# A change to a kernel

A Trainium2 kernel in raw Bass. Each change is traced through the code before it is run; then its result is given, and at the end why.

## The inputs

From the reference program:

~~~python
kernel_name = 'mk_xattn_seq_d1_seqx_r8_5d478d'
_drawn_inputs = setup_inputs
def setup_inputs(seed: int=0):
    np.random.seed(seed)
    _w = jnp.asarray
    def _rec_inputs():
        import jax
        import jax.numpy as jnp
        _rk = jax.random.key(seed)
        x = -0.0002928 + 1 * jax.random.normal(jax.random.fold_in(_rk, 1), (1, 1024, 128), jnp.float32)
        _lenS = 1024 - jax.random.randint(jax.random.fold_in(_rk, 7), (1,), 0, max(1, 1024 // 4) + 1, jnp.int32)
        _lenS2 = 6404 - jax.random.randint(jax.random.fold_in(_rk, 8), (1,), 0, max(1, 6404 // 4) + 1, jnp.int32)
        _ctx_1024P = jax.random.normal(jax.random.fold_in(_rk, 11), (1, 16, 128), jnp.float32)
        _ctx_1024c = jax.random.dirichlet(jax.random.fold_in(_rk, 511), 0.3 * jnp.ones((16,), jnp.float32), (1, 6404))
        _ctx_1024t = jnp.einsum('bsk,bkd->bsd', _ctx_1024c, _ctx_1024P)
        _ctx_1024t = _ctx_1024t * jax.lax.rsqrt(jnp.mean(jnp.square(_ctx_1024t)) + 1e-12) * 0.953939
        ctx_1024 = -1.39393e-06 + 0.999914 * (_ctx_1024t + 0.3 * jax.random.normal(jax.random.fold_in(_rk, 611), (1, 6404, 128), jnp.float32))
        return (x, ctx_1024)
    x, ctx_1024 = _rec_inputs()
    def _L0_xattn_setup():
        import jax, jax.numpy as jnp
        import numpy as np
        N_HEADS, D_MODEL, D_K, D_V = (16, 128, 64, 64)
        B, S = (2, 256)
        key = jax.random.key(seed)
        k = jax.random.split(key, 7)
        s = 1.0 / np.sqrt(D_MODEL)
        return {'input_Q': jax.random.normal(k[0], (B, S, D_MODEL), jnp.float32), 'input_K': jax.random.normal(k[1], (B, S, D_MODEL), jnp.float32), 'input_V': jax.random.normal(k[2], (B, S, D_MODEL), jnp.float32), 'W_Q': jax.random.normal(k[3], (D_MODEL, N_HEADS * D_K), jnp.float32) * s, 'W_K': jax.random.normal(k[4], (D_MODEL, N_HEADS * D_K), jnp.float32) * s, 'W_V': jax.random.normal(k[5], (D_MODEL, N_HEADS * D_V), jnp.float32) * s, 'W_O': jax.random.normal(k[6], (N_HEADS * D_V, D_MODEL), jnp.float32) * s}
    _L0_xattn_all = _L0_xattn_setup()
    _L0_xattn_in = {k: v for k, v in _L0_xattn_all.items() if k in ('W_Q', 'W_K', 'W_V', 'W_O')}
    del _L0_xattn_all
    return {'x': x, 'ctx_1024': ctx_1024, 'L0_xattn_W_Q': _L0_xattn_in['W_Q'], 'L0_xattn_W_K': _L0_xattn_in['W_K'], 'L0_xattn_W_V': _L0_xattn_in['W_V'], 'L0_xattn_W_O': _L0_xattn_in['W_O']}
def setup_inputs(seed=0):
    import zlib
    import numpy as np
    out = dict(_drawn_inputs(seed))
    spreads = {}
    factors = {}
    for name, (base, spread) in spreads.items():
        noise = np.random.default_rng([zlib.crc32(name.encode()), seed]).standard_normal(out[name].shape)
        drawn = base * np.exp(spread * noise) if base else spread * noise
        out[name] = jnp.asarray(drawn.astype(out[name].dtype))
    for name, factor in factors.items():
        out[name] = (out[name] * factor).astype(out[name].dtype)
    return out
~~~

## The kernel

This version passes the check below. Parts that the changes do not touch are left out, as marked.

~~~python
import concourse.bass as bass
from concourse import mybir
from contextlib import ExitStack
F32 = mybir.dt.float32
I32 = mybir.dt.int32
ALU = mybir.AluOpType
ACT = mybir.ActivationFunctionType
AX = mybir.AxisListType
def cross_attention_kernel(nc: bass.Bass, xT: bass.AP, x: bass.AP, ctxT: bass.AP, w_q: bass.AP,
                           w_k: bass.AP, w_v: bass.AP, w_o: bass.AP, out: bass.AP):
    D, NQ = xT.shape
    NK = ctxT.shape[1]
    HD = w_q.shape[1]
    DH = 64
    PAIRS = HD // (2 * DH)
    SCALE = float(DH) ** -0.5
    P = 128
    QH = 512
    NQH = NQ // QH
    QT = NQ // P
    PASSES = PAIRS * NQH
    CHUNKS = -(-NK // P)
    LAST_KEYS = NK - (CHUNKS - 1) * P
    FULL_CHUNKS = NK // P
    UNITS = PASSES * FULL_CHUNKS + 1
    LEFT = LAST_KEYS
    LEFT_AT = FULL_CHUNKS * P
    LEFT_ROWS = 2 * PAIRS * LEFT
    LEFT_STEP, LEFT_EXP_STEP = 40, 27
    LEFT_WORK = {15: "kl", 17: "vl", 19: "wt", 21: "gl", 23: "sl", 25: "vw"}
    Y_LEFT_STEP = 30
    LEFT_KINDS = ("kl", "vl", "wt", "gl", "sl", "vw", "yl")
    GROUPS = ((0, 1), (2, 3), (4, 5), (6,), (7,))
    EARLY_GROUPS = 2
    BLOCK = 4
    BK = BLOCK * P
    FULL_BLOCKS = NK // BK
    TAIL_KEYS = NK - FULL_BLOCKS * BK
    TAIL_CHUNKS = CHUNKS - FULL_BLOCKS * BLOCK
    TAIL_COLS = TAIL_CHUNKS * P
    BLOCKS = FULL_BLOCKS + 1
    KEY_COLS = CHUNKS * P
    TAIL_AT = FULL_BLOCKS * BK
    AHEAD = 2
    RING = 4
    EPS = 1e-5
    WARM_UP = 4
    SUM_MOST, SUM_LEAST = 1e20, 1e-20
    SQ = 32
    QUADS = P // SQ
    SQUARES = 2 * QH // SQ
    TURN_STEP, FOLD_STEP, INV_STEP = 2, 4, 9
    assert NQH == 2 and BLOCKS == 13 and TAIL_CHUNKS == 3 and QT == 8
    assert CHUNKS == FULL_CHUNKS + 1 and LEFT_ROWS == DH
    def chunks_of(t):
        return CHUNKS if t == PASSES - 1 else FULL_CHUNKS
    def place(u):
        t = min(u // FULL_CHUNKS, PASSES - 1)
        return t, u - t * FULL_CHUNKS
    def work_at(t, c):
        pair, h = t // 2, t % 2
        if t == 0 and c in LEFT_WORK:
            return (LEFT_WORK[c], 0, 0)
        if t == PASSES - 1 and c == Y_LEFT_STEP:
            return ("yl", 0, 0)
        if h == 0:
            if t == 0 and c in (0, 1, 7):
                return {0: ("k", 0, 1), 1: ("v", 0, 1), 7: ("q", 0, 1)}[c]
            at = c - 2 if t == 0 else c
            if at >= 0 and at % 4 == 0 and at // 4 + 2 < BLOCKS:
                return ("k", pair, at // 4 + 2)
            if at >= 2 and at % 4 == 2 and at // 4 + 2 < BLOCKS:
                return ("v", pair, at // 4 + 2)
        elif pair + 1 < PAIRS and c in (0, 36, 38, 40, 42, 44):
            n = (0, 36, 38, 40, 42, 44).index(c)
            return (("q", "q", "k", "v", "k", "v")[n], pair + 1, (0, 1, 0, 0, 1, 1)[n])
        return None
    FIRST = [("a", 0, 0), ("q", 0, 0), ("k", 0, 0), ("v", 0, 0)]
    WHOLE = FIRST[:2]
    COUNT = {}
    for found in FIRST + [work_at(t, c) for t in range(PASSES) for c in range(CHUNKS)] + [("d", PASSES - 1, 0)]:
        if found is not None:
            COUNT[found] = len(COUNT) + 1
    ctx = ExitStack()
    with ctx:
        def sb(name, shape, dt=F32):
            return ctx.enter_context(nc.sbuf_tensor(name, shape, dt))
        def pb(name, shape):
            return ctx.enter_context(nc.psum_tensor(name, shape, F32))
        def sem(name):
            return ctx.enter_context(nc.semaphore(name))
# ... lines 92 to 95 left out
        wk_sb = sb("wk_sb", [P, HD])
        wv_sb = sb("wv_sb", [P, HD])
        ctx_all = sb("ctx_all", [P, KEY_COLS])
        k_all = sb("k_all", [P, KEY_COLS])
        v_all = sb("v_all", [P, CHUNKS, 2 * DH])
# ... lines 101 to 111 left out
        inv_dram = nc.dram_tensor("inv_dram", [PASSES, 2 * QH], F32, kind="Internal").ap()
# ... lines 113 to 131 left out
        use_general = sb("use_general", [1, 1], I32)
        wq_turned = y
        g_row = k_all[:, 0:KEY_COLS]
        g_w = sb("g_w", [P, 3, 2 * DH])
        g_q = sb("g_q", [P, P])
        g_k = sb("g_k", [P, BK])
        g_v = sb("g_v", [P, 2 * DH])
        g_p = sb("g_p", [P, P])
        g_pT = sb("g_pT", [P, P])
        g_acc = sb("g_acc", [P, P])
        g_max = sb("g_max", [P, 1])
        g_bias = sb("g_bias", [P, 1])
        g_sum = sb("g_sum", [P, 1])
# ... lines 145 to 147 left out
        o_ps = pb("o_ps", [P, 2, QH])
        w_ps = pb("w_ps", [P, 2, QH])
# ... lines 150 to 154 left out
        chunk_loaded = sem("chunk_loaded")
        ctx_loaded = [sem(f"ctx_loaded{i}") for i in range(BLOCKS)]
        first_w_loaded = {kind: sem(f"first_w{kind}_loaded") for kind in "kqv"}
        rest_w_loaded = sem("rest_w_loaded")
        zeros_ready = sem("zeros_ready")
        consts_ready = sem("consts_ready")
        work_done = sem("work_done")
        first_copied = sem("first_copied")
        work_ready = sem("work_ready")
# ... lines 164 to 178 left out
        inv_written = sem("inv_written")
        inv_loaded = sem("inv_loaded")
        limits_done = sem("limits_done")
        left_zeroed = sem("left_zeroed")
        v_left_ready = sem("v_left_ready")
        left_ready = sem("left_ready")
        left_loaded = sem("left_loaded")
# ... lines 186 to 199 left out
        identity_ready = sem("identity_ready")
# ... lines 201 to 219 left out
        def part(n):
            return slice(n * DH, (n + 1) * DH)
# ... lines 222 to 225 left out
        def spread(buf, head):
            return buf.rearrange("p (n h k) -> p n h k", h=2, k=LEFT)[:, :, head, :]
        def spread_wide(head):
            return v_wide[part(head), :].rearrange("p (n m) -> p n m", n=PAIRS)[:, :, head * LEFT:(head + 1) * LEFT]
        def banks_of(found):
            if found == FIRST[0]:
                return [s_ps[:, 1, 0:QH], s_ps[:, 1, 0:QH]]
            if found in (FIRST[1], FIRST[3]):
                return [o_ps[:, 0, :], o_ps[:, 1, :]]
            return [w_ps[:, 0, :], w_ps[:, 1, :]]
        def first_key(found):
            return P if found == FIRST[2] else 0
        def pieces_of(found):
            one, two = banks_of(found)
            if found == FIRST[0]:
                return one[part(0), 0:P], k_all[part(0), 0:P], two[part(1), 0:P], k_all[part(1), 0:P]
            w = QH // 2
            return one[:, 0:w], q_sb[:, 0, 0:w], two[:, 0:w], q_sb[:, 0, w:QH]
        def target_of(found):
            kind, at, b = found
            if kind == "a":
                return k_all[:, 0:P], P
            if kind == "k":
                skip = first_key(found)
                return k_all[:, b * BK + skip:b * BK + cols_in(b, at)], cols_in(b, at) - skip
            if kind == "v":
                n = cols_in(b, at) // P
                return v_all[:, b * BLOCK:b * BLOCK + n, :].rearrange("p n d -> p (n d)"), cols_in(b, at)
            if kind == "q":
                return q_sb[:, at % 2, b * QH:(b + 1) * QH], QH
            return inv_sum[:, :], QH
        G_CHUNKS_TAIL = TAIL_CHUNKS
        TAIL_SLOT = FULL_BLOCKS
        G_BLOCKS = BLOCKS
        G_TAKES = G_BLOCKS + CHUNKS
# ... lines 261 to 271 left out
        def g_nothing(*_):
            pass
# ... lines 274 to 281 left out
        def _(sp):
# ... lines 283 to 297 left out
            def load_left(t):
                pair, h = t // 2, t % 2
                if t == 0:
                    sp.wait_ge(left_ready, 1)
                else:
                    sp.wait_ge(left_added, t)
                for head in range(2):
                    row = h * DH + (2 * pair + head) * LEFT
                    sp.dma_start(left_rows[:, head * QH:(head + 1) * QH], p_left[row:row + LEFT, :]).then_inc(left_loaded, 16)
            load_left(0)
            sp.wait_ge(left_zeroed, 2)
            for t in range(PASSES - 1):
                sp.wait_ge(quad_sums_ready, t + 1)
                for i in range(QUADS):
                    sp.dma_start(quad_rows[:, i, :], quad_sums[i * SQ:(i + 1) * SQ, :]).then_inc(quad_rows_loaded, 16)
                sp.wait_ge(inv_lines_ready, t + 1)
                sp.dma_start(inv_dram[t, :].rearrange("(j a) -> j a", a=SQ), inv_lines[:, :]).then_inc(inv_written, 16)
                sp.wait_ge(inv_written, 16 * (t + 1))
                if t > 0:
# ... lines 317 to 323 left out
                                 .partition_broadcast(LEFT)).then_inc(inv_left_loaded, 16)
                if t + 1 < PASSES - 1:
                    load_left(t + 1)
            def general():
                def load_weights(pair):
                    sp.wait_ge(g_taken, G_TAKES * 2 * QT * pair + 1)
                    for n, w in enumerate((w_q, w_k, w_v)):
                        sp.dma_start(g_w[:, n, :], w[:, bass.ds(pair * 2 * DH, 2 * DH)]).then_inc(g_w_loaded, 16)
                def load_blocks(pair, t, head, n):
                    for taken, step in ((0, 1), (G_BLOCKS, BLOCK)):
                        with sp.Fori(0, FULL_BLOCKS) as b:
                            sp.wait_ge(g_taken, G_TAKES * n + b * step + taken + 1)
                            sp.dma_start(ctx_all[:, 0:BK], ctxT[:, bass.ds(b * BK, BK)]).then_inc(g_ctx_loaded, 16)
                g_loops(sp, load_weights, g_nothing, load_blocks)
# ... lines 338 to 354 left out
        def _(pool):
# ... lines 356 to 360 left out
                                    base=0, pattern=[[-1, P]], channel_multiplier=1).then_inc(identity_ready, 1)
            nc.gpsimd.memset(v_wide[:, :], 0.0).then_inc(left_zeroed, 1)
            nc.gpsimd.memset(inv_left[:, :], 1.0).then_inc(left_zeroed, 1)
            for t in range(PASSES - 1):
                pair, h = t // 2, t % 2
                pool.wait_ge(o_a_ready, t + 1)
                pool.wait_ge(o_b_ready, t + 1)
                nc.gpsimd.tensor_tensor(out=o_b[:, :], in0=o_a[:, :], in1=o_b[:, :], op=ALU.add).then_inc(o_added, 1)
                pool.wait_ge(o_added, t + 1)
                pool.wait_ge(inv_loaded, 32 * (t + 1))
                nc.gpsimd.tensor_tensor(out=attn[:, pair, h * QH:(h + 1) * QH], in0=o_b[:, :], in1=inv_sum[:, :],
                                        op=ALU.mult).then_inc(norm_done, 1)
            pool.wait_ge(left_loaded, 32 * (PASSES - 1))
            pool.wait_ge(inv_left_loaded, 32 * (PASSES - 1))
            nc.gpsimd.tensor_tensor(out=p_left[:, :], in0=p_left[:, :], in1=inv_left[:, :],
                                    op=ALU.mult).then_inc(left_norm_done, 1)
        @block.tensor
        def _(pe):
            def scores(u):
                t, c = place(u)
                pair, h = t // 2, t % 2
                if u >= 2:
                    pe.wait_ge(probs_ready, u - 1)
                if u == 0:
                    pe.wait_ge(work_ready, COUNT["q", 0, 0])
                    pe.wait_ge(first_copied, COUNT["q", 0, 0])
                if c == 0 and u > 0:
                    pe.wait_ge(work_ready, COUNT["q", pair, h])
                if u == 1:
                    pe.wait_ge(work_ready, COUNT["k", 0, 0])
                if u > 0 and c % BLOCK == 0 and h == 0:
                    pe.wait_ge(work_ready, COUNT["k", pair, c // BLOCK])
                for half in range(2):
                    for head in range(2):
                        last = nc.tensor.matmul(s_ps[part(half), u % 2, head * QH:(head + 1) * QH],
# ... lines 396 to 398 left out
            def product(u):
                t, c = place(u)
                if c == 0 and t > 0:
                    pe.wait_ge(o_a_ready, t)
                    pe.wait_ge(o_b_ready, t)
                if c % BLOCK == 0 and t % 2 == 0:
                    pe.wait_ge(work_ready, COUNT["v", t // 2, c // BLOCK])
                pe.wait_ge(probs_ready, u + 1)
                for rows in range(2):
                    for head in range(2):
                        last = nc.tensor.matmul(o_ps[part(head), rows, :], v_all[part(rows), c, part(head)],
                                                probs[part(rows), u % RING, head * QH:(head + 1) * QH],
                                                start=(c == 0), stop=(c == chunks_of(t) - 1))
                last.then_inc(pv_done, 1)
            def work(found):
# ... lines 414 to 428 left out
                    return
                if found == FIRST[3]:
                    pe.wait_ge(first_copied, COUNT["q", 0, 0])
                    pe.wait_ge(work_ready, COUNT["q", 0, 0])
                if found not in FIRST:
                    pe.wait_ge(work_ready, COUNT[found] - 1)
                if kind in "kqv":
                    if at == 0:
                        pe.wait_ge(first_w_loaded[kind], 16)
# ... lines 438 to 457 left out
                for rows in range(2):
                    for head in range(2):
# ... lines 460 to 468 left out
                        n = target_of(found)[1]
                        last = nc.tensor.matmul(banks[rows][part(head), 0:n], weights, moving, start=True, stop=True)
                last.then_inc(work_done, 1)
            def left_work(found):
                kind = found[0]
                pe.wait_ge(work_ready, COUNT[found] - 1)
                pe.wait_ge(rest_w_loaded, 48)
                if kind in ("kl", "vl"):
                    pe.wait_ge(ctx_loaded[FULL_BLOCKS], 16)
                    w_sb = wk_sb if kind == "kl" else wv_sb
                    for pair in range(PAIRS):
                        for rows in range(2):
                            for head in range(2):
                                at = pair * P + head * DH
                                last = nc.tensor.matmul(w_ps[part(head), rows, pair * LEFT:(pair + 1) * LEFT],
                                                        w_sb[part(rows), at:at + DH], ctx_all[part(rows), LEFT_AT:NK],
                                                        start=True, stop=True)
                elif kind == "wt":
                    pe.wait_ge(identity_ready, 2)
                    for pair in range(PAIRS):
                        for rows in range(2):
                            for head in range(2):
                                at = pair * P + head * DH
                                last = nc.tensor.matmul(w_ps[part(head), rows, pair * DH:(pair + 1) * DH],
                                                        wq_sb[part(rows), at:at + DH], identity[part(rows), part(rows)],
                                                        start=True, stop=True)
                elif kind == "gl":
                    for pair in range(PAIRS):
                        for head in range(2):
                            for half in range(2):
                                last = nc.tensor.matmul(w_ps[part(half), head, pair * LEFT:(pair + 1) * LEFT],
                                                        wq_turned[part(head), pair, part(half)],
                                                        k_left[part(head), pair * LEFT:(pair + 1) * LEFT],
                                                        start=True, stop=True)
                elif kind == "sl":
                    for h in range(NQH):
                        pe.wait_ge(x_loaded[h], 16)
                    for rows in range(2):
                        for h in range(NQH):
                            last = nc.tensor.matmul(w_ps[part(h), rows, :], g_left[part(rows), :],
                                                    xT_sb[part(rows), h * QH:(h + 1) * QH], start=True, stop=True)
                elif kind == "yl":
                    pe.wait_ge(left_norm_done, 1)
                    for j in range(QT // 2):
                        for h in range(NQH):
                            for half in range(2):
                                at = j * P + half * DH
                                last = nc.tensor.matmul(w_ps[part(half), h, j * D:(j + 1) * D],
                                                        p_left[part(h), at:at + DH], vw_left[part(h), :],
                                                        start=True, stop=True)
                else:
                    pe.wait_ge(xres_loaded, 32)
                    for pair in range(PAIRS):
                        for rows in range(2):
                            for h in range(NQH):
                                if 2 * pair + h < PASSES - 1:
                                    last = nc.tensor.matmul(w_ps[part(h), rows, 0:D],
                                                            v_wide[part(rows), pair * LEFT_ROWS:(pair + 1) * LEFT_ROWS],
                                                            wo_sb[part(rows), pair, :], start=(pair == 0),
                                                            stop=(2 * (pair + 1) + h >= PASSES - 1))
                last.then_inc(work_done, 1)
# ... lines 530 to 538 left out
            for u in range(UNITS):
                if u + AHEAD < UNITS:
                    scores(u + AHEAD)
                found = work_at(*place(u))
                if found is not None and found[0] in LEFT_KINDS:
                    left_work(found)
                elif found is not None:
                    work(found)
                product(u)
            work(("d", PASSES - 1, 0))
            def project_output(t, pairs):
                for pair in pairs:
                    last = nc.tensor.matmul(y_ps[t], attn[:, pair, t * P:(t + 1) * P], wo_sb[:, pair, :],
                                            start=(pair == 0), stop=(pair == PAIRS - 1))
                return last
# ... lines 554 to 560 left out
            pe.wait_ge(last_norm_done, 1)
            project_output(4, [PAIRS - 1]).then_inc(y_done, 1)
            project_output(5, range(PAIRS)).then_inc(y_done, 1)
            pe.wait_ge(work_ready, COUNT["d", PASSES - 1, 0])
            project_output(6, range(PAIRS)).then_inc(y_done, 1)
            pe.wait_ge(y_taken, 2)
            pe.wait_ge(exact_ready, 1)
# ... lines 568 to 610 left out
        def _(act):
            def exps(u):
                if u >= RING:
                    act.wait_ge(pv_done, u - RING + 1)
                    act.wait_ge(sums_done, u - RING + 1)
                act.wait_ge(scores_ready, u + 1)
                nc.scalar.activation(probs[:, u % RING, :], s_ps[:, u % 2, :], ACT.Exp, scale=SCALE).then_inc(probs_ready, 1)
            def copy_first(found):
                mine, target, _, _ = pieces_of(found)
                act.wait_ge(work_done, COUNT[found])
                nc.scalar.activation(target, mine, ACT.Copy).then_inc(first_copied, 1)
            act.dma_start(wq_sb[:, 0:2 * DH], w_q[:, 0:2 * DH]).then_inc(first_w_loaded["q"], 16)
            act.dma_start(xT_sb[:, 0:QH], xT[:, 0:QH]).then_inc(x_loaded[0], 16)
            for found in WHOLE:
                copy_first(found)
            exps(0)
            exps(1)
            for u in range(UNITS):
                t, c = place(u)
                if u + AHEAD < UNITS:
                    exps(u + AHEAD)
                if t == 0 and c == LEFT_EXP_STEP:
                    act.wait_ge(work_ready, COUNT["sl", 0, 0])
                    nc.scalar.activation(p_left[:, :], p_left[:, :], ACT.Exp, scale=SCALE).then_inc(left_ready, 1)
                if c == chunks_of(t) - 1:
                    act.wait_ge(pv_done, u + 1)
# ... lines 637 to 639 left out
            def general():
                def head_of_tile(pair, t, head, n):
                    def copy_k(b, slot):
                        cols = TAIL_COLS if slot == TAIL_SLOT else BK
                        act.wait_ge(g_k_done, G_BLOCKS * n + b + 1)
                        nc.scalar.activation(g_k[:, 0:cols], kq_ps[:, 0:cols], ACT.Copy).then_inc(g_k_ready, 1)
                    g_blocks(act, copy_k)
                    act.wait_ge(g_row_step, 5 * n + 2)
                    nc.scalar.activation(g_row[:, 0:NK], g_row[:, 0:NK], ACT.Exp, bias=g_bias[:, 0:1], scale=SCALE,
                                         accum_out=g_sum[:, 0:1]).then_inc(g_exp_done, 1)
                    def copy_vp(b, slot):
                        for m in range(G_CHUNKS_TAIL if slot == TAIL_SLOT else BLOCK):
                            act.wait_ge(g_vp_done, CHUNKS * n + BLOCK * b + m + 1)
                            nc.scalar.activation(g_v[:, :], v_ps[:, 0:2 * DH], ACT.Copy)
                            nc.scalar.activation(g_pT[:, :], kq_ps[:, 0:P], ACT.Copy).then_inc(g_vp_ready, 1)
                    g_blocks(act, copy_vp)
                g_loops(act, g_nothing, g_nothing, head_of_tile)
# ... lines 657 to 670 left out
        def _(dve):
# ... lines 672 to 674 left out
            def add_banks(target, banks):
                return nc.vector.tensor_reduce(out=target, in_=banks.rearrange("p r n -> p n r"), axis=AX.X, op=ALU.add)
            def take(found):
                target, n = target_of(found)
                if found[0] == "d":
                    dve.wait_ge(norm_done, found[1])
                dve.wait_ge(work_done, COUNT[found])
                if found in WHOLE:
                    _, _, mine, target = pieces_of(found)
                    nc.vector.tensor_copy(target, mine).then_inc(work_ready, 1)
                    return
                banks = o_ps if found == FIRST[3] else w_ps
                add_banks(target, banks[:, :, 0:n]).then_inc(work_ready, 1)
            def add_sums(u):
                t, c = place(u)
                rows = LAST_KEYS if c == FULL_CHUNKS else P
                dve.wait_ge(probs_ready, u + 1)
                if c == 0:
                    nc.vector.tensor_copy(sums[:, t % 2, :], probs[:, u % RING, :]).then_inc(sums_done, 1)
                else:
                    dve.wait_ge(sums_done, u)
                    if t < PASSES - 1 and c == LEFT_STEP + AHEAD + 1:
                        dve.wait_ge(left_added, t + 1)
                    nc.vector.tensor_tensor(out=sums[0:rows, t % 2, :], in0=sums[0:rows, t % 2, :],
                                            in1=probs[0:rows, u % RING, :], op=ALU.add).then_inc(sums_done, 1)
# ... lines 700 to 762 left out
            for u in range(UNITS):
# ... lines 764 to 769 left out
                found = work_at(t, c)
                if found is not None and found[0] in LEFT_KINDS:
                    take_left(found)
                elif found is not None:
                    take(found)
                if u + AHEAD < UNITS:
                    add_sums(u + AHEAD)
# ... lines 777 to 786 left out
            dve.wait_ge(pv_done, UNITS)
            nc.vector.tensor_tensor(out=o_a[:, :], in0=o_a[:, :], in1=o_ps[:, 1, :], op=ALU.add).then_inc(o_added, 1)
            take(("d", last, 0))
            dve.wait_ge(work_ready, COUNT["d", last, 0])
            nc.vector.reciprocal(inv_sum[:, :], inv_sum[:, :]).then_inc(inv_ready, 1)
            dve.wait_ge(o_added, PASSES)
            dve.wait_ge(inv_ready, 1)
# ... lines 794 to 818 left out
                        nc.vector.tensor_scalar(out=y[:, t, :], in0=y[:, t, :], scalar1=mean_var[:, t, 0:1],
                                                scalar2=rstd[:, t:t + 1], op0=ALU.subtract,
                                                op1=ALU.mult).then_inc(ln_done, 1)
            dve.wait_ge(work_ready, COUNT["yl", 0, 0])
            layer_norm(0, (0, 1))
            for n in range(2):
                nc.vector.tensor_reduce(out=limits[:, n, last:PASSES], in_=inv_sum[:, :], axis=AX.X,
# ... lines 826 to 887 left out
def kernel(**inputs):
# ... lines 889 to 904 left out
    args = [nc.dram_tensor(n, a.shape, mb.dt.from_np(a.dtype), kind="ExternalInput").ap() for n, a in arrays.items()]
    out = nc.dram_tensor("out_0", x.shape, mb.dt.from_np(x.dtype), kind="ExternalOutput").ap()
# ... lines 907 to 910 left out
~~~

## The check

Each version is built for the chip and then run in the instruction-level simulator with its race detector on. The run must end, and the outputs must be finite and agree with the reference within bounds. A version can fail by a data race, a semaphore race, a deadlock, NaN or inf, wrong values, a read of memory that it has not written, or a refusal by the build. The simulator fills memory that was never written with NaN and refuses most reads of bytes that still belong to an earlier tile.

## Change 1, to the kernel above

~~~diff
--- before.py
+++ after.py
@@ -50,6 +50,11 @@
     QUADS = P // SQ
     SQUARES = 2 * QH // SQ
     TURN_STEP, FOLD_STEP, INV_STEP = 2, 4, 9
+    NEXT_STEPS = (0, 36, 38, 39, 40, 42, 43, 44)
+    KEY_OF = ((3, 2, 0, 1), (1, 0, 2, 3))
+    NORM_STEP, W_FORMS_STEP = 13, 20
+    LEFT_BEHIND = 7
+    FORM_COLS = 2 * 3 * P
     assert NQH == 2 and BLOCKS == 13 and TAIL_CHUNKS == 3 and QT == 8
     assert CHUNKS == FULL_CHUNKS + 1 and LEFT_ROWS == DH
     def chunks_of(t):
@@ -57,6 +62,14 @@
     def place(u):
         t = min(u // FULL_CHUNKS, PASSES - 1)
         return t, u - t * FULL_CHUNKS
+    def by_seven(pair, b):
+        return pair > 0 and 0 <= b < FULL_BLOCKS
+    def seven_index(pair, b):
+        return (pair - 1) * FULL_BLOCKS + b
+    def key_chunk(t, c, head):
+        if by_seven(t // 2, c // BLOCK):
+            return c - c % BLOCK + KEY_OF[head][c % BLOCK]
+        return c
     def work_at(t, c):
         pair, h = t // 2, t % 2
         if t == 0 and c in LEFT_WORK:
@@ -67,20 +80,24 @@
             if t == 0 and c in (0, 1, 7):
                 return {0: ("k", 0, 1), 1: ("v", 0, 1), 7: ("q", 0, 1)}[c]
             at = c - 2 if t == 0 else c
+            if by_seven(pair, at // 4 + 2) and at % 4 < 2:
+                return ("rk"[at % 4], pair, at // 4 + 2)
             if at >= 0 and at % 4 == 0 and at // 4 + 2 < BLOCKS:
                 return ("k", pair, at // 4 + 2)
             if at >= 2 and at % 4 == 2 and at // 4 + 2 < BLOCKS:
                 return ("v", pair, at // 4 + 2)
-        elif pair + 1 < PAIRS and c in (0, 36, 38, 40, 42, 44):
-            n = (0, 36, 38, 40, 42, 44).index(c)
-            return (("q", "q", "k", "v", "k", "v")[n], pair + 1, (0, 1, 0, 0, 1, 1)[n])
+        elif pair + 1 < PAIRS and c in NEXT_STEPS:
+            n = NEXT_STEPS.index(c)
+            return ("qqrkvrkv"[n], pair + 1, (0, 1, 0, 0, 0, 1, 1, 1)[n])
         return None
     FIRST = [("a", 0, 0), ("q", 0, 0), ("k", 0, 0), ("v", 0, 0)]
     WHOLE = FIRST[:2]
-    COUNT = {}
+    COUNT, READY = {}, {}
     for found in FIRST + [work_at(t, c) for t in range(PASSES) for c in range(CHUNKS)] + [("d", PASSES - 1, 0)]:
         if found is not None:
             COUNT[found] = len(COUNT) + 1
+            READY[found] = READY[before] + (before[0] != "r") if len(COUNT) > 1 else 1
+            before = found
     ctx = ExitStack()
     with ctx:
         def sb(name, shape, dt=F32):
@@ -132,13 +149,15 @@
         use_general = sb("use_general", [1, 1], I32)
         wq_turned = y
         g_row = k_all[:, 0:KEY_COLS]
-        g_w = sb("g_w", [P, 3, 2 * DH])
-        g_q = sb("g_q", [P, P])
-        g_k = sb("g_k", [P, BK])
-        g_v = sb("g_v", [P, 2 * DH])
-        g_p = sb("g_p", [P, P])
-        g_pT = sb("g_pT", [P, P])
-        g_acc = sb("g_acc", [P, P])
+        c_forms = sb("c_forms", [P, 2, FORM_COLS])
+        w_forms = sb("w_forms", [P, 6, 2 * DH])
+        crossed = sb("crossed", [P, BLOCK, P])
+        forms_dram = nc.dram_tensor("forms_dram", [FULL_BLOCKS, P, FORM_COLS], F32, kind="Internal").ap()
+        g_all = c_forms[:, :, :].rearrange("p s n -> p (s n)")
+        g_w = g_all[:, 0:3 * P].rearrange("p (n d) -> p n d", n=3)
+        g_q = g_all[:, 3 * P:4 * P]
+        g_k = g_all[:, 4 * P:4 * P + BK]
+        g_v, g_p, g_pT, g_acc = (g_all[:, n * P:(n + 1) * P] for n in range(8, 12))
         g_max = sb("g_max", [P, 1])
         g_bias = sb("g_bias", [P, 1])
         g_sum = sb("g_sum", [P, 1])
@@ -179,6 +198,16 @@
         inv_written = sem("inv_written")
         inv_loaded = sem("inv_loaded")
         limits_done = sem("limits_done")
+        turned_ctx_loaded = sem("turned_ctx_loaded")
+        c_form_step = sem("c_form_step")
+        c_forms_ready = sem("c_forms_ready")
+        c_forms_stored = [sem(f"c_forms_stored{i}") for i in range(2)]
+        c_forms_loaded = [sem(f"c_forms_loaded{i}") for i in range(2)]
+        turned_w_loaded = sem("turned_w_loaded")
+        w_forms_ready = sem("w_forms_ready")
+        crossed_ready = sem("crossed_ready")
+        crossed_summed = sem("crossed_summed")
+        seven_step = sem("seven_step")
         left_zeroed = sem("left_zeroed")
         v_left_ready = sem("v_left_ready")
         left_ready = sem("left_ready")
@@ -227,6 +256,16 @@
             return buf.rearrange("p (n h k) -> p n h k", h=2, k=LEFT)[:, :, head, :]
         def spread_wide(head):
             return v_wide[part(head), :].rearrange("p (n m) -> p n m", n=PAIRS)[:, :, head * LEFT:(head + 1) * LEFT]
+        def form(half, pair, b, i, n):
+            at = (3 * i + n) * P
+            return c_forms[part(half), seven_index(pair, b) % 2, at:at + P]
+        def w_form(half, n, i):
+            return w_forms[part(half), n, part(i)]
+        def seven_slots(b):
+            other = w_ps[:, 1 - b % 2, :].rearrange("p (n k) -> p n k", k=P)
+            pair_at, m1_at = (2, 1) if b % 2 == 0 else (0, 3)
+            return (w_ps[:, b % 2, :].rearrange("p (j s n) -> p j s n", j=2, s=2),
+                    other[:, pair_at:pair_at + 2, :], other[:, m1_at, :])
         def banks_of(found):
             if found == FIRST[0]:
                 return [s_ps[:, 1, 0:QH], s_ps[:, 1, 0:QH]]
@@ -304,12 +343,57 @@
                 for head in range(2):
                     row = h * DH + (2 * pair + head) * LEFT
                     sp.dma_start(left_rows[:, head * QH:(head + 1) * QH], p_left[row:row + LEFT, :]).then_inc(left_loaded, 16)
-            load_left(0)
+            def load_turned(b):
+                if b > 0:
+                    sp.wait_ge(c_forms_ready, b)
+                if b > 1:
+                    sp.wait_ge(c_forms_stored[b % 2], 16 * (b // 2))
+                for half in range(2):
+                    sp.dma_start(crossed[part(half), :, :].rearrange("p n k -> p (n k)"),
+                                 ctxT[part(1 - half), b * BK:(b + 1) * BK]).then_inc(turned_ctx_loaded, 16)
+                one = b % 2
+                sp.dma_start(c_forms[part(one), b % 2, :].rearrange("p (i f k) -> p i f k", i=2, f=3)[:, :, 2, :],
+                             ctxT[part(1 - one), b * BK:(b + 1) * BK].rearrange("p (i e k) -> p i e k", i=2, e=2)[:, :, 1, :]
+                             ).then_inc(turned_ctx_loaded, 16)
+            def store_forms(b):
+                sp.wait_ge(c_forms_ready, b + 1)
+                sp.dma_start(forms_dram[b, :, :], c_forms[:, b % 2, :]).then_inc(c_forms_stored[b % 2], 16)
+            def load_forms(pair, b):
+                n = seven_index(pair, b)
+                if n < 2:
+                    for slot in range(2):
+                        sp.wait_ge(c_forms_stored[slot], 16 * (FULL_BLOCKS // 2))
+                else:
+                    sp.wait_ge(work_done, COUNT["k", pair - (b < 2), (b - 2) % FULL_BLOCKS])
+                sp.dma_start(c_forms[:, n % 2, :], forms_dram[b, :, :]).then_inc(c_forms_loaded[n % 2], 16)
+            def load_turned_w(pair):
+                if pair > 1:
+                    sp.wait_ge(work_done, COUNT["k", pair - 1, FULL_BLOCKS - 1])
+                for half in range(2):
+                    sp.dma_start(w_forms[part(half), 0, :], w_k[part(1 - half), pair * P:(pair + 1) * P]
+                                 ).then_inc(turned_w_loaded, 16)
+            load_turned(0)
+            for b in range(FULL_BLOCKS):
+                if b == LEFT_BEHIND:
+                    load_left(0)
+                store_forms(b)
+                if b + 1 < FULL_BLOCKS:
+                    load_turned(b + 1)
             sp.wait_ge(left_zeroed, 2)
             for t in range(PASSES - 1):
+                pair, h = (t + 1) // 2, (t + 1) % 2
+                if h == 1 and pair + 1 < PAIRS:
+                    load_turned_w(pair + 1)
+                    for b in range(2):
+                        load_forms(pair + 1, b)
+                if h == 0:
+                    for b in range(2, 5):
+                        load_forms(pair, b)
                 sp.wait_ge(quad_sums_ready, t + 1)
                 for i in range(QUADS):
                     sp.dma_start(quad_rows[:, i, :], quad_sums[i * SQ:(i + 1) * SQ, :]).then_inc(quad_rows_loaded, 16)
+                if h == 0:
+                    load_forms(pair, 5)
                 sp.wait_ge(inv_lines_ready, t + 1)
                 sp.dma_start(inv_dram[t, :].rearrange("(j a) -> j a", a=SQ), inv_lines[:, :]).then_inc(inv_written, 16)
                 sp.wait_ge(inv_written, 16 * (t + 1))
@@ -324,6 +408,9 @@
                                  .partition_broadcast(LEFT)).then_inc(inv_left_loaded, 16)
                 if t + 1 < PASSES - 1:
                     load_left(t + 1)
+                if h == 0:
+                    for b in range(6, FULL_BLOCKS):
+                        load_forms(pair, b)
             def general():
                 def load_weights(pair):
                     sp.wait_ge(g_taken, G_TAKES * 2 * QT * pair + 1)
@@ -361,15 +448,77 @@
                                     base=0, pattern=[[-1, P]], channel_multiplier=1).then_inc(identity_ready, 1)
             nc.gpsimd.memset(v_wide[:, :], 0.0).then_inc(left_zeroed, 1)
             nc.gpsimd.memset(inv_left[:, :], 1.0).then_inc(left_zeroed, 1)
-            for t in range(PASSES - 1):
-                pair, h = t // 2, t % 2
+            def add_halves(t):
                 pool.wait_ge(o_a_ready, t + 1)
                 pool.wait_ge(o_b_ready, t + 1)
                 nc.gpsimd.tensor_tensor(out=o_b[:, :], in0=o_a[:, :], in1=o_b[:, :], op=ALU.add).then_inc(o_added, 1)
+            def norm(t):
+                pair, h = t // 2, t % 2
                 pool.wait_ge(o_added, t + 1)
                 pool.wait_ge(inv_loaded, 32 * (t + 1))
                 nc.gpsimd.tensor_tensor(out=attn[:, pair, h * QH:(h + 1) * QH], in0=o_b[:, :], in1=inv_sum[:, :],
                                         op=ALU.mult).then_inc(norm_done, 1)
+            def form_keys(b):
+                one, two = part(b % 2), part(1 - b % 2)
+                as_is = ctx_all[:, b * BK:(b + 1) * BK].rearrange("p (i e k) -> p i e k", i=2, e=2)
+                turned_ctx = crossed[:, :, :].rearrange("p (i e) k -> p i e k", i=2)
+                forms = c_forms[:, b % 2, :].rearrange("p (i f k) -> p i f k", i=2, f=3)
+                pool.wait_ge(ctx_loaded[b], 16)
+                pool.wait_ge(chunk_loaded, 16)
+                pool.wait_ge(turned_ctx_loaded, 48 * (b + 1))
+                if b > 0:
+                    pool.wait_ge(c_forms_ready, b)
+                nc.gpsimd.tensor_tensor(out=forms[one, :, 0:2, :], in0=as_is[one, :, :, :], in1=turned_ctx[one, :, :, :],
+                                        op=ALU.add).then_inc(c_form_step, 1)
+                pool.wait_ge(c_form_step, 3 * b + 1)
+                nc.gpsimd.tensor_tensor(out=forms[two, :, 0, :], in0=as_is[two, :, 1, :], in1=turned_ctx[two, :, 0, :],
+                                        op=ALU.subtract).then_inc(c_form_step, 1)
+                pool.wait_ge(c_form_step, 3 * b + 2)
+                nc.gpsimd.tensor_tensor(out=forms[two, :, 1, :], in0=as_is[two, :, 0, :], in1=as_is[two, :, 1, :],
+                                        op=ALU.add).then_inc(c_form_step, 1)
+                pool.wait_ge(c_form_step, 3 * b + 3)
+                nc.gpsimd.tensor_tensor(out=forms[two, :, 2, :], in0=turned_ctx[two, :, 0, :], in1=turned_ctx[two, :, 1, :],
+                                        op=ALU.add).then_inc(c_forms_ready, 1)
+            def form_weights(pair):
+                as_is, turned_w = wk_sb[:, pair * P:(pair + 1) * P], w_forms[:, 0, :]
+                pool.wait_ge(rest_w_loaded, 48)
+                pool.wait_ge(turned_w_loaded, 32 * pair)
+                nc.gpsimd.tensor_tensor(out=w_forms[:, 1, :], in0=turned_w, in1=as_is, op=ALU.subtract)
+                nc.gpsimd.tensor_tensor(out=w_forms[:, 2, :], in0=as_is, in1=turned_w, op=ALU.subtract)
+                for i in range(2):
+                    mine, other = part(i), part(1 - i)
+                    nc.gpsimd.tensor_tensor(out=w_forms[:, 3, mine], in0=turned_w[:, mine], in1=as_is[:, other],
+                                            op=ALU.subtract)
+                    nc.gpsimd.tensor_tensor(out=w_forms[:, 4, mine], in0=as_is[:, other], in1=as_is[:, mine],
+                                            op=ALU.subtract)
+                    last = nc.gpsimd.tensor_tensor(out=w_forms[:, 5, mine], in0=turned_w[:, mine], in1=turned_w[:, other],
+                                                   op=ALU.subtract)
+                last.then_inc(w_forms_ready, 1)
+            def sum_crossed(pair, b):
+                n = seven_index(pair, b)
+                pool.wait_ge(crossed_ready, 3 * (n + 1))
+                m4, m3, m1 = (1, 2, 3) if b % 2 == 0 else (2, 3, 1)
+                nc.gpsimd.tensor_tensor(out=crossed[:, m4, :], in0=crossed[:, m4, :], in1=crossed[:, 0, :],
+                                        op=ALU.subtract).then_inc(crossed_summed, 1)
+                pool.wait_ge(crossed_summed, 2 * n + 1)
+                nc.gpsimd.tensor_tensor(out=crossed[:, 0, :], in0=crossed[:, m3, :], in1=crossed[:, m1, :],
+                                        op=ALU.subtract).then_inc(crossed_summed, 1)
+            pool.wait_ge(identity_ready, 2)
+            pool.wait_ge(left_zeroed, 2)
+            for b in range(FULL_BLOCKS):
+                form_keys(b)
+            pool.wait_ge(c_forms_ready, FULL_BLOCKS)
+            for t in range(1, PASSES):
+                for c in range(FULL_CHUNKS):
+                    if c == 0:
+                        add_halves(t - 1)
+                    found = work_at(t, c)
+                    if found is not None and found[0] == "r":
+                        sum_crossed(found[1], found[2])
+                    if c == NORM_STEP:
+                        norm(t - 1)
+                    if c == W_FORMS_STEP and t % 2 == 1 and t // 2 + 1 < PAIRS:
+                        form_weights(t // 2 + 1)
             pool.wait_ge(left_loaded, 32 * (PASSES - 1))
             pool.wait_ge(inv_left_loaded, 32 * (PASSES - 1))
             nc.gpsimd.tensor_tensor(out=p_left[:, :], in0=p_left[:, :], in1=inv_left[:, :],
@@ -382,14 +531,14 @@
                 if u >= 2:
                     pe.wait_ge(probs_ready, u - 1)
                 if u == 0:
-                    pe.wait_ge(work_ready, COUNT["q", 0, 0])
+                    pe.wait_ge(work_ready, READY["q", 0, 0])
                     pe.wait_ge(first_copied, COUNT["q", 0, 0])
                 if c == 0 and u > 0:
-                    pe.wait_ge(work_ready, COUNT["q", pair, h])
+                    pe.wait_ge(work_ready, READY["q", pair, h])
                 if u == 1:
-                    pe.wait_ge(work_ready, COUNT["k", 0, 0])
+                    pe.wait_ge(work_ready, READY["k", 0, 0])
                 if u > 0 and c % BLOCK == 0 and h == 0:
-                    pe.wait_ge(work_ready, COUNT["k", pair, c // BLOCK])
+                    pe.wait_ge(work_ready, READY["k", pair, c // BLOCK])
                 for half in range(2):
                     for head in range(2):
                         last = nc.tensor.matmul(s_ps[part(half), u % 2, head * QH:(head + 1) * QH],
@@ -402,11 +551,12 @@
                     pe.wait_ge(o_a_ready, t)
                     pe.wait_ge(o_b_ready, t)
                 if c % BLOCK == 0 and t % 2 == 0:
-                    pe.wait_ge(work_ready, COUNT["v", t // 2, c // BLOCK])
+                    pe.wait_ge(work_ready, READY["v", t // 2, c // BLOCK])
                 pe.wait_ge(probs_ready, u + 1)
                 for rows in range(2):
                     for head in range(2):
-                        last = nc.tensor.matmul(o_ps[part(head), rows, :], v_all[part(rows), c, part(head)],
+                        last = nc.tensor.matmul(o_ps[part(head), rows, :],
+                                                v_all[part(rows), key_chunk(t, c, head), part(head)],
                                                 probs[part(rows), u % RING, head * QH:(head + 1) * QH],
                                                 start=(c == 0), stop=(c == chunks_of(t) - 1))
                 last.then_inc(pv_done, 1)
@@ -429,9 +579,9 @@
                     return
                 if found == FIRST[3]:
                     pe.wait_ge(first_copied, COUNT["q", 0, 0])
-                    pe.wait_ge(work_ready, COUNT["q", 0, 0])
+                    pe.wait_ge(work_ready, READY["q", 0, 0])
                 if found not in FIRST:
-                    pe.wait_ge(work_ready, COUNT[found] - 1)
+                    pe.wait_ge(work_ready, READY[found] - 1)
                 if kind in "kqv":
                     if at == 0:
                         pe.wait_ge(first_w_loaded[kind], 16)
@@ -469,9 +619,40 @@
                         n = target_of(found)[1]
                         last = nc.tensor.matmul(banks[rows][part(head), 0:n], weights, moving, start=True, stop=True)
                 last.then_inc(work_done, 1)
+            def seven_first(found):
+                _, pair, b = found
+                n, one, two = seven_index(pair, b), b % 2, 1 - b % 2
+                main, extra, m1 = seven_slots(b)
+                pe.wait_ge(work_ready, READY[found] - 1)
+                pe.wait_ge(w_forms_ready, pair)
+                pe.wait_ge(c_forms_loaded[n % 2], 16 * (n // 2 + 1))
+                for i in range(2):
+                    g = part(1 - i)
+                    nc.tensor.matmul(main[g, 0, 1, :], w_form(one, 0, 1 - i), form(one, pair, b, i, 0), start=True, stop=True)
+                    nc.tensor.matmul(extra[g, 0, :], w_form(two, 5, i), form(two, pair, b, i, 2), start=True, stop=True)
+                for i in range(2):
+                    h = part(i)
+                    at = pair * P + i * DH
+                    nc.tensor.matmul(main[h, 1, 1, :], wk_sb[part(one), at:at + DH], form(one, pair, b, i, 1),
+                                     start=True, stop=True)
+                    last = nc.tensor.matmul(m1[h, :], w_form(two, 3, i), form(two, pair, b, i, 0), start=True, stop=True)
+                last.then_inc(work_done, 1)
+            def seven_second(found):
+                _, pair, b = found
+                n, one, two = seven_index(pair, b), b % 2, 1 - b % 2
+                main, extra, _ = seven_slots(b)
+                pe.wait_ge(crossed_ready, 3 * (n + 1))
+                for i in range(2):
+                    nc.tensor.matmul(extra[part(i), 1, :], w_form(two, 4, i), form(two, pair, b, i, 1), start=True, stop=True)
+                for i in range(2):
+                    at = b * BK + 2 * i * P
+                    nc.tensor.matmul(main[part(i), 1, 0, :], w_form(one, 1, i), form(one, pair, b, i, 2), start=True, stop=True)
+                    last = nc.tensor.matmul(main[part(1 - i), 0, 0, :], w_form(one, 2, 1 - i), ctx_all[part(one), at:at + P],
+                                            start=True, stop=True)
+                last.then_inc(work_done, 1)
             def left_work(found):
                 kind = found[0]
-                pe.wait_ge(work_ready, COUNT[found] - 1)
+                pe.wait_ge(work_ready, READY[found] - 1)
                 pe.wait_ge(rest_w_loaded, 48)
                 if kind in ("kl", "vl"):
                     pe.wait_ge(ctx_loaded[FULL_BLOCKS], 16)
@@ -542,6 +723,10 @@
                 found = work_at(*place(u))
                 if found is not None and found[0] in LEFT_KINDS:
                     left_work(found)
+                elif found is not None and found[0] == "r":
+                    seven_first(found)
+                elif found is not None and found[0] == "k" and by_seven(found[1], found[2]):
+                    seven_second(found)
                 elif found is not None:
                     work(found)
                 product(u)
@@ -561,7 +746,7 @@
             pe.wait_ge(last_norm_done, 1)
             project_output(4, [PAIRS - 1]).then_inc(y_done, 1)
             project_output(5, range(PAIRS)).then_inc(y_done, 1)
-            pe.wait_ge(work_ready, COUNT["d", PASSES - 1, 0])
+            pe.wait_ge(work_ready, READY["d", PASSES - 1, 0])
             project_output(6, range(PAIRS)).then_inc(y_done, 1)
             pe.wait_ge(y_taken, 2)
             pe.wait_ge(exact_ready, 1)
@@ -619,6 +804,18 @@
                 mine, target, _, _ = pieces_of(found)
                 act.wait_ge(work_done, COUNT[found])
                 nc.scalar.activation(target, mine, ACT.Copy).then_inc(first_copied, 1)
+            def cross(pair, b):
+                n = seven_index(pair, b)
+                act.wait_ge(work_done, COUNT["r", pair, b])
+                if n == 0:
+                    act.wait_ge(c_forms_ready, FULL_BLOCKS)
+                else:
+                    act.wait_ge(work_ready, READY["k", pair - (b == 0), (b - 1) % FULL_BLOCKS])
+                apart = w_ps[:, :, :].rearrange("p r (s k) -> p (r s) k", k=P)[:, 1 + b % 2 * 2:6 + b % 2 * 2:2, :]
+                for half in range(2):
+                    nc.scalar.activation(crossed[part(1 - half), 1:4, :], apart[part(half), :, :],
+                                         ACT.Copy).then_inc(crossed_ready, 1)
+                nc.scalar.activation(crossed[:, 0, :], seven_slots(b)[2], ACT.Copy).then_inc(crossed_ready, 1)
             act.dma_start(wq_sb[:, 0:2 * DH], w_q[:, 0:2 * DH]).then_inc(first_w_loaded["q"], 16)
             act.dma_start(xT_sb[:, 0:QH], xT[:, 0:QH]).then_inc(x_loaded[0], 16)
             for found in WHOLE:
@@ -629,8 +826,11 @@
                 t, c = place(u)
                 if u + AHEAD < UNITS:
                     exps(u + AHEAD)
+                found = work_at(t, c)
+                if found is not None and found[0] == "r":
+                    cross(found[1], found[2])
                 if t == 0 and c == LEFT_EXP_STEP:
-                    act.wait_ge(work_ready, COUNT["sl", 0, 0])
+                    act.wait_ge(work_ready, READY["sl", 0, 0])
                     nc.scalar.activation(p_left[:, :], p_left[:, :], ACT.Exp, scale=SCALE).then_inc(left_ready, 1)
                 if c == chunks_of(t) - 1:
                     act.wait_ge(pv_done, u + 1)
@@ -685,6 +885,21 @@
                     return
                 banks = o_ps if found == FIRST[3] else w_ps
                 add_banks(target, banks[:, :, 0:n]).then_inc(work_ready, 1)
+            def take_seven(found):
+                _, pair, b = found
+                n = seven_index(pair, b)
+                main, extra, _ = seven_slots(b)
+                target = k_all[:, b * BK:(b + 1) * BK].rearrange("p (j e k) -> p j e k", j=2, e=2)
+                both = crossed[:, 0:2, :] if b % 2 == 0 else crossed[:, 0:3:2, :]
+                dve.wait_ge(work_done, COUNT[found])
+                dve.wait_ge(crossed_summed, 2 * (n + 1))
+                nc.vector.tensor_tensor(out=target[:, :, 0, :], in0=both, in1=main[:, :, 0, :],
+                                        op=ALU.subtract).then_inc(seven_step, 1)
+                nc.vector.tensor_reduce(out=target[:, :, 1, :], in_=main.rearrange("p j s k -> p j k s"), axis=AX.X,
+                                        op=ALU.add)
+                dve.wait_ge(seven_step, n + 1)
+                nc.vector.tensor_tensor(out=target[:, :, 0, :], in0=target[:, :, 0, :], in1=extra,
+                                        op=ALU.subtract).then_inc(work_ready, 1)
             def add_sums(u):
                 t, c = place(u)
                 rows = LAST_KEYS if c == FULL_CHUNKS else P
@@ -770,7 +985,9 @@
                 found = work_at(t, c)
                 if found is not None and found[0] in LEFT_KINDS:
                     take_left(found)
-                elif found is not None:
+                elif found is not None and found[0] == "k" and by_seven(found[1], found[2]):
+                    take_seven(found)
+                elif found is not None and found[0] != "r":
                     take(found)
                 if u + AHEAD < UNITS:
                     add_sums(u + AHEAD)
@@ -787,7 +1004,7 @@
             dve.wait_ge(pv_done, UNITS)
             nc.vector.tensor_tensor(out=o_a[:, :], in0=o_a[:, :], in1=o_ps[:, 1, :], op=ALU.add).then_inc(o_added, 1)
             take(("d", last, 0))
-            dve.wait_ge(work_ready, COUNT["d", last, 0])
+            dve.wait_ge(work_ready, READY["d", last, 0])
             nc.vector.reciprocal(inv_sum[:, :], inv_sum[:, :]).then_inc(inv_ready, 1)
             dve.wait_ge(o_added, PASSES)
             dve.wait_ge(inv_ready, 1)
@@ -819,7 +1036,7 @@
                         nc.vector.tensor_scalar(out=y[:, t, :], in0=y[:, t, :], scalar1=mean_var[:, t, 0:1],
                                                 scalar2=rstd[:, t:t + 1], op0=ALU.subtract,
                                                 op1=ALU.mult).then_inc(ln_done, 1)
-            dve.wait_ge(work_ready, COUNT["yl", 0, 0])
+            dve.wait_ge(work_ready, READY["yl", 0, 0])
             layer_norm(0, (0, 1))
             for n in range(2):
                 nc.vector.tensor_reduce(out=limits[:, n, last:PASSES], in_=inv_sum[:, :], axis=AX.X,
~~~

### Trace

1. Hunks in order.
- Constants `NEXT_STEPS`, `KEY_OF`, `NORM_STEP`=13, `W_FORMS_STEP`=20, `FORM_COLS`=768; helpers `by_seven`, `seven_index`, `key_chunk`.
- `work_at` gains kind "r"; `READY` counts `work_ready` without "r".
- New `c_forms` [128,2,768], `w_forms`, `crossed`, `forms_dram`; `g_*` become views of `c_forms`; ten semaphore names.
- `seven_slots` cuts `w_ps` into `main`, `extra`, `m1`.
- SP: `load_turned`, `store_forms`, `load_forms`, `load_turned_w`; `load_left(0)` moves to b=7.
- Pool: `form_keys`, `form_weights`, `sum_crossed`; `norm` moves to c=13.
- PE: `READY` waits, `key_chunk`, `seven_first`, `seven_second`.
- ACT: `cross`. DVE: `take_seven`.

2. `READY`. An item's value is its predecessor's plus 1 unless the predecessor is "r". So "r" and its "k" share a value, which `take_seven` produces. `seven_first` waits `READY-1`, the previous take, which frees `w_ps`. `COUNT` still follows `work_done`, which "r" increments. Both agree.

3. Schedule, pair 1. At t=1: r/k/v for block 0 at c=38,39,40 and block 1 at 42,43,44. At t=2: block b has r at c=4(b-2), up to b=11 at c=36; block 12 fails `by_seven` and takes the old path at c=40,42. `seven_index` runs 0..83. Index 83 uses slot 1 and waits 16·42 on `c_forms_loaded[1]`, and 42 odd indices are loaded.

4. Space. Added 6144+3072+2048 = 11264 bytes; removed 1536+2048+5·512 = 6144. Net growth is 5 KiB, and the total cannot be formed because declarations are left out. The `g_*` views end at column 12·128 = 1536 = 2·768, in bounds.

5. `form_keys`. Can the load of block b+1 overwrite `crossed` early? `sp.wait_ge(c_forms_ready, b)` covers the last Pool op, which is chained behind the other three by `c_form_step`. Slot reuse waits `c_forms_stored[b % 2]` ≥ 16·(b//2): b=2 waits for store 0, b=11 for 80, which is stores 1,3,5,7,9. `turned_ctx_loaded` needs 48 per block, and the next three DMAs issue only after `c_forms_ready`, so no later DMA fills the count. All six forms get written in both halves, form 2 of `one` by DMA.

6. SP order against deadlock. Loop t=0 has pair 0, h=1: `load_turned_w(1)` and `load_forms(1,0..1)` wait only for stores (96 each). Loop t=1: `load_forms(1,2)` waits k(1,0) at pass 1 c=39, b=4 waits k(1,2) at pass 2 c=1, then `quad_sums_ready` 2, then b=5 waits k(1,3) at c=5. After the inverse chain b=6 is loaded, needed at c=16. Pool runs `norm(1)` at c=13 and its next `sum_crossed` at c=16. Nothing in the printed lines makes the inverse chain need c≥13. `turn_sums`, `fold_sums` and `invert_rows` are left out. In pass 0, `load_left(0)` waits `left_ready` (c=27), which needs no forms. No cycle is visible.

7. PSUM banks. For b=0, `main` is bank 0, `extra` is bank 1 slots 2,3 and `m1` is bank 1 slot 1. Row half `one` writes only bank b%2 and `two` only the other, so different row tiles keep to different banks, as the Trainium skill's "PSUM — Partial Sum Buffer" requires. Every matmul has `start=True, stop=True`, so nothing accumulates. ACT reads after `work_done` of "r"; `seven_second` waits `crossed_ready` ≥ 3(n+1); DVE waits `work_done` of "k". The three engines take turns.

8. Slices in `cross`. b=0 gives `1:6:2`, flat slots 1,3,5, which are `main[0,1]`, `main[1,1]` and `m1`. The slot-5 copy lands in `crossed[:,3]`, the `m1` of `(1,2,3)`. b=1 gives 3,5,7: `m1`, `main[0,1]`, `main[1,1]`, matching `(2,3,1)`. All are written in both halves by `seven_first`.

9. Values, b=0, keys A,B,C,D, x0/x1 the feature halves, W0/W1 the weight halves. For head h with own chunks (e0,e1):
- M1 = (W0h−W1g)(e1₁−e0₀)
- `main[h,1,1]` = W0h(e1₀+e1₁)
- `main[h,1,0]` = (W1h−W0h)e1₁
Their reduce gives W0h·e1₀+W1h·e1₁, the key of e1: B for head 0 at slot 3, D for head 1. `main[g,0]` = W1g(e0₀+e0₁)+(W0g−W1g)e0₀, the key of e0: head 1 gets A at slot 1 and head 0 gets C. `KEY_OF[0][1]`=2, `[0][3]`=1, `[1][1]`=0, `[1][3]`=3 match.

10. Slot 2, partitions h. It holds crossed M3 − crossed M1 − `main[h,1,0]` − `extra[h,1]`. For h=0 the crossed terms come from i=1 (C,D): W0₁(D0+D1) − (W0₁−W1₀)(D1−C0). The subtracted terms belong to i=0: (W1₀−W0₀)B1 and (W1₁−W1₀)(A1+B1). The W0₁·D0 term has nothing to cancel it, and `KEY_OF[0][2]`=0 asks for head 0's key of A, W0₀A0+W1₀A1. The chunks disagree.

11. Slot 0, partitions g=0. `main[0,0,1]` came from i=1. The crossing brings in partitions 1, from i=0: W1₁(A0+A1) − M1 with the uncrossed M1 on partitions 0, also i=0: (W0₀−W1₁)(B1−A0). Subtracted: (W0₀−W1₀)C0 and `extra[0,0]` from i=1, (W1₁−W1₀)(C0+D0). The sum holds A, B, C and D terms, while `KEY_OF[0][0]`=3 wants D.

12. Recheck of steps 10 and 11 against `form_keys`. The view is `(i f k)` with `as_is` `(i e k)`, so i selects the chunk pair: i=0 is (A,B), i=1 is (C,D). `form(…, i, n)` uses the same i. Within one pair the products combine properly. For i=0: M4−M1 = W1₁A1+W1₁B1+W0₀A0−W0₀B1 (W1₁A0 terms: +1 from M4, −1 from M1). Subtracting (W1₀−W0₀)B1 and (W1₁−W1₀)(A1+B1) leaves W0₀A0+W1₀A1, the key of A for head 0. These subtracted terms are `main[:,1,0]` and `extra[:,1]`, so M4−M1 must be at j=1.

13. Correction: steps 10 and 11 swapped the order of `both`. `sum_crossed` leaves M4−M1 in `crossed[:, m4]` (index 1 or 2) and M3−M1 in `crossed[:, 0]`. So j=1 receives M4−M1, giving A at slot 2 for head 0, `KEY_OF[0][2]`=0. j=0 on partitions 0 receives step 10's i=1 terms: W0₁D0+W0₁C0+W1₀D1−W1₀C0, with W0₁ here meaning half 0 of head 1. `extra[0,0]` uses `w_form(two,5,i)`, where the turned half on `two` is W0, not W1: (W0₁−W0₀)(C0+D0). Subtracting it and (W0₀−W1₀)C0 leaves W0₀D0+W1₀D1, key D, `KEY_OF[0][0]`=3. The values agree, and odd b mirrors the halves.

14. Same-engine neighbours. In `take_seven` the unsignalled reduce writes e=1; the third op touches only e=0 after `seven_step`. PE reads e=1 via the third op's `work_ready`. The next `cross` waits that same `work_ready` before overwriting `crossed`. In `sum_crossed`, the overwrite of `crossed[:,0]` waits 2n+1. In `form_weights` the eight ops write disjoint bytes and read only `wk_sb` and form 0, and only the last signals. The Trainium skill's "GPSIMD Engine Reference" states that each core takes its own partitions in FIFO order and that completion needs all eight. Overwrites for pair 2 follow `turned_w_loaded`, which follows k(1,11). The next `load_turned_w` follows PE work that waited `w_forms_ready`.

15. Operands. Pool touches only SBUF, with equal start partitions. Each DVE op has one PSUM input. `cross` shifts 64 partitions on ACT; the Trainium skill does not say whether that is refused.

16. `norm` moved later. The writers of `o_a`, `o_b` and `inv_sum` and their waits are partly left out; `norm_done` counts are unchanged.

17. Forecast. No printed line yields a certain fault. The riskiest new access is `crossed`, shared by DMA, ACT, Pool and DVE. It is closed by `act.wait_ge(work_ready, READY["k", …])` and by `c_forms_ready` ≥ 12. Residual risks are a race report on the unsignalled ops, the partition shift, and space. A pass is expected.

Verdict before the run: it passes the check (chance of passing: 66 in 100).

### Result

The version passed the check.

## Why change 1 passed

A near version failed with a data race:

~~~text
PsumBankConflict: PSUM bank conflict (core 0): Activation READ(w_ps) and the earlier PE WRITE(w_ps) both use PSUM bank 6, partitions 0-31, and nothing orders them: the earlier instruction is PE instruction #1168 and engine Activation is only synchronized with PE instructions through #1157.
Prior Instruction I-2806 :  PE Matmult out=[dt.float32@w_ps_set+256:[[1024, 64], [1, 128]]] in=[dt.float32@c_forms_set+256:[[1536, 64], [1, 128]], dt.float32@w_forms_set+128:[[768, 64], [1, 64]]] start_tensor_calc=True stop_tensor_calc=True tile_size=(64, 64) tile_position=(0, 0) 
[cut]
~~~

From that version to this one:

~~~diff
--- before.py
+++ after.py
@@ -501,4 +501,5 @@
                 nc.gpsimd.tensor_tensor(out=crossed[:, m4, :], in0=crossed[:, m4, :], in1=crossed[:, 0, :],
                                         op=ALU.subtract).then_inc(crossed_summed, 1)
+                pool.wait_ge(crossed_summed, 2 * n + 1)
                 nc.gpsimd.tensor_tensor(out=crossed[:, 0, :], in0=crossed[:, m3, :], in1=crossed[:, m1, :],
                                         op=ALU.subtract).then_inc(crossed_summed, 1)
@@ -641,4 +642,5 @@
                 n, one, two = seven_index(pair, b), b % 2, 1 - b % 2
                 main, extra, _ = seven_slots(b)
+                pe.wait_ge(crossed_ready, 3 * (n + 1))
                 for i in range(2):
                     nc.tensor.matmul(extra[part(i), 1, :], w_form(two, 4, i), form(two, pair, b, i, 1), start=True, stop=True)
~~~

The tightest spot is `w_ps` between the "r" and "k" halves of a block. After `seven_first`, `cross` on ACT reads flat slots 1, 3 and 5 (even b). `seven_second` then writes `main[…, 1, 0, :]` and `main[…, 0, 0, :]`, slots 2 and 0 of the bank that holds slots 1 and 3; its `extra[…, 1, :]` is slot 7, in the bank of slot 5.

The bytes are disjoint. But the Trainium skill's "PSUM — Partial Sum Buffer" states that two engines on one bank and quadrant collide even at different columns. The message applies the same rule.

The line that orders them is `pe.wait_ge(crossed_ready, 3 * (n + 1))`, met only after the three copies of block n.

The near version lacks that line. It also lacks `pool.wait_ge(crossed_summed, 2 * n + 1)`, which orders two Pool ops on `crossed` in SBUF and has no part in this message. Its prior instruction writes `w_ps_set+256`, slot j=1, s=0 of the first bank. It reads `c_forms_set+256` (form 2 of i=0) and `w_forms_set+128` (form 1). That is `main[part(i), 1, 0, :]` of `seven_second` with i=0 and even b. The ACT read is a copy in `cross`, the only printed ACT reader of `w_ps` in the main loop. Its only wait on PE is `work_done` of "r", hence synchronized through #1157 and not #1168. The gap of 11 matches the matmuls after `seven_first`: four in `product`, four in `scores`, two into `extra`, then this one.

The old path never met this hazard. There ACT did not read `w_ps` in the printed main loop, and PE and DVE alternated through `work_done` and `work_ready`. By the skill page the missing wait risks a collision error and wrong reads on the chip (not run).

The trace in hindsight. Step 7 decided it: it cited the `crossed_ready` wait in `seven_second`. Step 17 ranked `crossed` as riskiest rather than `w_ps`.

False steps:
- Step 6: `load_turned_w(1)` is said to "wait only for stores"; `pair > 1` is false, so it has no wait of its own.
- Step 10: "holds crossed M3 − crossed M1"; slot 2 receives crossed M4 minus uncrossed M1, giving key A.
- Step 11: slot 0 receives crossed M3 − crossed M1, and "(W1₁−W1₀)(C0+D0)" is (W0₁−W0₀)(C0+D0), giving key D. Step 13 corrected steps 10 and 11.

Steps 4, 6 and 16 rested on left-out lines. The result settles space, deadlock, the unsignalled ops and ACT's 64-partition shift for build and simulator only.

To carry over. When one PSUM work item is split into two matmul groups with another engine's read between them, check that the second group waits for that read, judged by bank and quadrant rather than by the columns touched.
